# A change to a kernel

A Trainium2 kernel in raw Bass. Each change is traced through the code before it is run; then its result is given, and at the end why.

## The inputs

The reference program's inputs, by name, type and shape:

~~~text
L0_attn_x: float32 [4, 256, 256]
L0_attn_norm1_w: float32 [256]
L0_attn_left_W: float32 [256, 256]
L0_attn_left_b: float32 [256]
L0_attn_right_W: float32 [256, 256]
L0_attn_right_b: float32 [256]
L0_attn_conv_w: float32 [4, 256]
L0_attn_conv_b: float32 [256]
L0_attn_ga_W: float32 [256, 256]
L0_attn_ga_b: float32 [256]
L0_attn_gx_W: float32 [256, 256]
L0_attn_gx_b: float32 [256]
L0_attn_a_param: float32 [256]
L0_attn_out_W: float32 [256, 256]
L0_attn_out_b: float32 [256]
L0_attn_norm2_w: float32 [256]
L0_attn_up1_W: float32 [256, 768]
L0_attn_up1_b: float32 [768]
L0_attn_up2_W: float32 [256, 768]
L0_attn_up2_b: float32 [768]
L0_attn_down_W: float32 [768, 256]
L0_attn_down_b: float32 [256]
L0_ffn_gate_w: float32 [256, 8]
L0_ffn_w1: float32 [8, 256, 1024]
L0_ffn_b1: float32 [8, 1024]
L0_ffn_w2: float32 [8, 1024, 256]
L0_ffn_b2: float32 [8, 256]
L0_c: float32 [4, 256]
L0_wmod: float32 [256, 1536]
~~~

## The kernel

This version passes the check below. Parts that the changes do not touch are left out, as marked.

~~~python
from contextlib import ExitStack
import concourse.bass as bass
from concourse import mybir
ALU = mybir.AluOpType
ACT = mybir.ActivationFunctionType
F32 = mybir.dt.float32
F32R = mybir.dt.float32r
I32 = mybir.dt.int32
BF16 = mybir.dt.bfloat16
P = 128
HT = 512
CAP = 320
# ... lines 13 to 16 left out
        self.filled, self.drained, self.at, self.next = [0] * 8, [0] * 8, {}, 0
# ... lines 18 to 21 left out
        self.at[key] = (b, self.filled[b], self.drained[b])
# ... lines 23 to 26 left out
        self.at[key] = (bank, self.filled[bank], self.drained[bank])
class Steps:
    def __init__(self, engine, sem):
        self.engine, self.sem, self.n = engine, sem, 0
# ... lines 31 to 38 left out
def adaln_block(nc, I, out):
    B, S, D = I["L0_attn_x"].shape
    H = I["L0_attn_left_W"].shape[1]
    F = I["L0_attn_up1_W"].shape[1]
    _, E = I["L0_ffn_gate_w"].shape
    FE = I["L0_ffn_w1"].shape[2]
    T = B * S
    NH = T // HT
    TT = T // P
    TH = HT // P
    BH = HT // S
    KD, KH, KF, KE = D // P, H // P, F // P, FE // P
    TAPS = I["L0_attn_conv_w"].shape[0]
    PAD = TAPS - 1
    assert KD == 2 and KH == KD and KF == 6 and NH == 2 and BH == 2 and E == 8 and KE == 8
    EPACK = KD * FE
    assert KE * D == EPACK
    names = [("norm1_w", KD), ("left_b", KH), ("right_b", KH), ("conv_w", TAPS * KH), ("conv_b", KH),
             ("ga_b", KH), ("gx_b", KH), ("a_param", KH), ("out_b", KD), ("norm2_w", KD),
# ... lines 58 to 73 left out
    def take_side(side, hf):
        for m in range(KH):
# ... lines 76 to 81 left out
    def take_gates(hf):
        for m in range(KH):
# ... lines 84 to 128 left out
    order.take(("ms2", 1))
    take_up(0, 4)
    order.take(("rb2", 1), drains=2)
    for dt in range(KD):
        order.take(("xr", 1, dt))
    take_up(0, 5)
    order.take(("down", 0, 0), drains=2)
    take_up(1, 0)
    order.take(("down", 0, 1), drains=2)
    take_up(1, 1)
    take_x2t(0)
    order.take(("logits", 0))
    take_up(1, 2)
    take_up(1, 3)
    take_xh2(0)
    take_up(1, 4)
    take_h2t(0)
    order.take(("places", 0))
    take_up(1, 5)
    take_down(1)
    for p in range(2):
        order.take(("x2t", 1, p))
    order.take(("logits", 1))
    order.skip(1)
# ... lines 153 to 160 stand in the diff
    take_at(("h2t", 1, 0), 7)
    take_at(("h2t", 1, 1), 0)
    for j in range(4):
        order.loop(("s1", j), j)
        order.loop(("rest", j), 4 + j)
    ctx = ExitStack()
    with ctx:
        sem = lambda n: ctx.enter_context(nc.semaphore(n))
        bank = [ctx.enter_context(nc.psum_tensor(f"bank{b}", [P, HT], F32)) for b in range(8)]
        filled = [sem(f"bank_filled{b}") for b in range(8)]
        drained = [sem(f"bank_drained{b}") for b in range(8)]
        SA, CA, GA, SB, CB, GB = range(6)
        top = [(nc.sbuf_base + 31) // 32 * 32]
        def at(name, off, shape, dt=F32):
            return nc.alloc_sbuf_tensor_at(name, [P, *shape], dt, offset=off)
        def region(size):
            off = top[0]
            top[0] += (size + 31) // 32 * 32
            return off
        def new(name, shape, dt=F32):
            n = 4
            for s in shape:
                n *= s
            return at(name, region(n), shape, dt)
# ... lines 185 to 198 left out
        stat = new("stat", [TT, 6])
        mv = new("mv", [TT, 2])
        std = new("std", [TT])
        rstd = new("rstd", [TT])
# ... lines 203 to 205 left out
        earlier, all_ones = new("earlier", [P], BF16), new("all_ones", [P], BF16)
        sel_16 = new("sel_16", [TT, E], BF16)
        slot_base = new("slot_base", [E])
        overflow = new("overflow", [1], I32)
        slot_a, slot_b = new("slot_a", [TT], I32), new("slot_b", [TT], I32)
# ... lines 211 to 213 left out
        lru = new("lru", [8, KH])
        a_col = new("a_col", [KH])
        o_rt = top[0]
        rt = new("rt", [9, TT, E])
        b2_row = at("b2_row", o_rt, [D])
        assert D <= 4 * TT * E
# ... lines 220 to 235 left out
        NM = KD * F
        second = ["up1", "up2", "down"]
        o_wm = top[0]
        wm_hi, wm_lo = new("wm_hi", [3, NM], F32R), new("wm_lo", [3, NM], F32R)
        o_raw = region(3 * NM * 4)
        raw_m = at("raw_m", o_raw, [3, NM])
        o_x = region(TT * D * 4)
        x_tok, x2_tok = at("x_tok", o_x, [TT, D]), at("x2_tok", o_x, [TT, D])
        o_r1 = region(2 * KF * T * 4)
        TB = KD * T * 4
        u = at("u", o_r1, [KH, T])
        square = at("square", o_r1, [KD, T])
        xn = at("xn", o_r1 + TB, [KD, T])
        ui, gel, y_all = (at(n, o_r1 + k * TB, [KH, T]) for n, k in (("ui", 2), ("gel", 3), ("y_all", 4)))
# ... lines 250 to 259 left out
        xhat = at("xhat", o_t + 6 * HB, [TT, D])
        o_rbuf = region(max(4 * BH * (S + PAD), TT * DX) * 4)
# ... lines 262 to 276 left out
        acc = at("acc", o_xT, [TT, D])
# ... lines 278 to 286 left out
        h2_rows = at("h2_rows", o_rbuf, [TT, DX])
# ... lines 288 to 303 left out
        EARLY = 5
# ... lines 305 to 315 left out
        def y_bank(e, k):
            if e < E - 1:
                b, base, need = order.at[("rest", 2 + k % 2)]
# ... lines 319 to 327 left out
        x_in = [sem(f"x_in{h}") for h in range(NH)]
# ... lines 329 to 332 left out
        wm_hi_done, wm_lo_done = sem("wm_hi_done"), sem("wm_lo_done")
# ... lines 334 to 340 left out
        conv_done = sem("conv_done")
# ... lines 342 to 351 left out
        b2_step, b2_ready = sem("b2_step"), sem("b2_ready")
        cw_turned, cw_kept, cw_cleared = sem("cw_turned"), sem("cw_kept"), sem("cw_cleared")
        picks_done, numbered, gathered = sem("picks_done"), sem("numbered"), sem("gathered")
        marks_done, blank_done, blank_in = sem("marks_done"), sem("blank_done"), sem("blank_in")
# ... lines 356 to 358 left out
        a_scattered, b_scattered = [sem(f"a_scattered{t}") for t in range(TT)], [sem(f"b_scattered{t}") for t in range(TT)]
# ... lines 360 to 363 left out
        w1_hi_done, w1_lo_done, w2_hi_done, w2_lo_done = sem("w1_hi_done"), sem("w1_lo_done"), sem("w2_hi_done"), sem("w2_lo_done")
# ... lines 365 to 390 left out
        def _(sp):
# ... lines 392 to 395 left out
            def load_m(n):
                sp.dma_start(raw_m[:, n].rearrange("p (k n) -> p k n", k=KF if second[n] == "down" else KD),
# ... lines 398 to 410 left out
            sp.wait_ge(wm_hi_done, 3)
            sp.wait_ge(wm_lo_done, 2)
# ... lines 413 to 415 left out
            def load_w1(e):
                sp.dma_start(e_raw1[:].rearrange("p (e k n) -> p e k n", e=1, k=KD), w1v[:, bass.ds(e, 1)]).then_inc(raw1_in, 16)
            def load_w2(e):
                sp.dma_start(e_raw2[:].rearrange("p (e k n) -> p e k n", e=1, k=KE), w2v[:, bass.ds(e, 1)]).then_inc(raw2_in, 16)
            load_w1(0)
# ... lines 421 to 428 left out
                n = P if k < ST - 1 else LAST
                sp.dma_start(by_expert[:, k * P:k * P + n, D:DX].rearrange("e p d -> p e d"),
                             blank[0:n, k:k + 1, :].to_broadcast([n, E, EXTRA])).then_inc(blank_in, 16)
            sp.wait_ge(rows_filled, 16)
            sp.wait_ge(blank_in, 16 * ST)
            sp.wait_ge(gb_bounded, 1)
            sp.dma_start(gb_table, c_row[0:B, :]).then_inc(table_in, 16)
            sp.wait_ge(table_in, 16)
            sp.dma_start(gbb[:].rearrange("p b d -> p (b d)"),
                         gb_table.rearrange("(o b) d -> o (b d)", o=1).to_broadcast([P, B * D])).then_inc(gbb_in, 16)
            sp.wait_ge(w1_lo_done, 1)
            load_w1(1)
            ov = overflowed(sp)
            with sp.If(ov == 0):
                def rows_of(buf, e, room, last):
                    r = buf[e * room:e * room + CAP]
                    return r[0:whole].rearrange("(k p) d -> p k d", p=P), r[CAP - last:CAP].rearrange("(c o) d -> c o d", o=1)
                def load_x(e):
                    if e:
                        a, b = rows_of(x_rows[:, 0:D], e, T, P)
                        sp.dma_start(xe_tok[e % 2][:, 0:ST - 1, :], a).then_inc(xe_in[e % 2], 16)
                        sp.dma_start(xe_tok[e % 2][:, ST - 1:ST, :], b).then_inc(xe_in[e % 2], 16)
                    a, b = rows_of(x_rows[:, D:DX], e, T, LAST)
                    sp.dma_start(meta[:, e, 0:ST - 1, :], a).then_inc(meta_in[e], 16)
# ... lines 453 to 463 stand in the diff
                b5, turned, _ = order.at[("rest", 1)]
                for e in range(-1, E):
                    if e == 0:
                        sp.wait_ge(rest_done, TT // 2)
                        sp.dma_start(out_view, x2_tok[:]).then_inc(base_in, 16)
                    if e + 3 < E:
                        if e >= 0:
                            sp.wait_ge(filled[b5], turned + e + 1)
                        load_x(e + 3)
                    if 0 <= e and e + 3 < E:
                        sp.wait_ge(w1_lo_done, e + 3)
                        load_w1(e + 3)
                    if 0 <= e and e + 2 < E:
                        sp.wait_ge(w2_lo_done, e + 2)
                        load_w2(e + 2)
                for s in range(2):
                    sp.wait_ge(y_added[s], 16 * ST * (E // 2))
            with sp.Else():
                for t in range(TT):
                    sp.wait_ge(a_scattered[t], 16)
                    sp.wait_ge(b_scattered[t], 16)
                sp.wait_ge(w1_hi_done, 2)
                sp.wait_ge(w2_hi_done, 1)
                sp.wait_ge(w1_lo_done, 2)
                sp.wait_ge(w2_lo_done, 1)
                load_w1(0)
                load_w2(0)
                with sp.Fori(1, E) as e:
                    sp.wait_ge(e1_hi_done, e)
                    sp.wait_ge(e1_lo_done, e)
                    load_w1(e)
# ... lines 495 to 497 left out
                for hf in range(NH):
                    sp.wait_ge(acc_done, (hf + 1) * TH)
                    sp.dma_start(out_view[:, hf * TH:(hf + 1) * TH, :], acc[:, hf * TH:(hf + 1) * TH, :]).then_inc(stored, 16)
                sp.wait_ge(stored, 16 * NH)
        @block.tensor
        def _(pe):
            def begin(key):
                b, _, need = order.at[key]
                if need:
                    pe.wait_ge(drained[b], need)
                return b, bank[b]
# ... lines 509 to 513 left out
            def transposes(key, src, n, rows_, step=P):
                b, ps = begin(key)
# ... lines 516 to 518 left out
            def product(key, w, x, k, n=HT):
                b, ps = begin(key)
# ... lines 521 to 525 left out
            def mean_square(key, hf, n):
                b, ps = begin(key)
# ... lines 528 to 533 left out
            def spread(key, hf):
                b, ps = begin(key)
# ... lines 536 to 539 left out
            hs = [slice(h * HT, (h + 1) * HT) for h in range(NH)]
            def warm(key, n):
                b, ps = begin(key)
# ... lines 543 to 559 left out
            b, ps = begin("mod_a")
# ... lines 561 to 564 left out
            both_dt = [begin(("xh", 0, dt)) for dt in range(KD)]
# ... lines 566 to 580 left out
            def whole_product(key, n, m, x, hf):
                b, ps = begin(key)
# ... lines 583 to 587 left out
            def wm(n, k):
                w = [x[:, n].rearrange("p (k n) -> p k n", k=k) for x in (wm_hi, wm_lo)]
                return lambda m: lambda c: tuple(x[:, c, m * P:(m + 1) * P] for x in w)
            def split_of(hi, lo, hf):
                return lambda c: (hi[:, c, hs[hf]], lo[:, c, hs[hf]])
            def wm_ready(n):
                pe.wait_ge(wm_hi_done, n)
                pe.wait_ge(wm_lo_done, min(n, 2))
                if n > 2:
                    pe.wait_ge(down_lo_done, 1)
            def side(name, n, hf, ms=range(KH)):
# ... lines 599 to 601 left out
            def stay_busy(key, w, n):
                b, ps = begin(key)
# ... lines 604 to 611 left out
            def gates(hf):
                pe.wait_ge(conv_done, KH * (hf + 1))
                for g in range(2):
                    pe.wait_ge(a_in[2 + g], 16)
                for m in range(KH):
# ... lines 617 to 621 left out
            def out_products(hf):
                pe.wait_ge(y_done, KH * (hf + 1))
# ... lines 624 to 634 left out
            mod_bank, ps = begin("mod_b")
# ... lines 636 to 644 left out
            b, ps = begin("gb")
# ... lines 646 to 651 left out
            any_w = wm_hi[:, 0]
# ... lines 653 to 660 left out
            def down(hf, dts=range(KD), between=None):
                wm_ready(3)
                for dt in dts:
                    w, v = wm(2, KF)(dt), split_of(v_hi, v_lo, hf)
                    b, ps = begin(("down", hf, dt))
# ... lines 666 to 673 left out
            def to_tokens(key, hf, src):
                for p in range(2):
                    b, ps = begin((key, hf, p))
# ... lines 677 to 681 left out
            def x2_and_logits(hf, dt):
                def bank_of(key):
                    return begin(key) if dt == 0 else (order.at[key][0], bank[order.at[key][0]])
# ... lines 685 to 699 left out
            def xhat2_rows(q):
                b, ps = begin(("xh2", 1, q))
# ... lines 702 to 706 left out
            def h2_rows_of(q):
                until_drained(("xh2", 1, q), KD)
                b, ps = begin(("h2t", 1, q))
# ... lines 710 to 722 left out
            def places(hf):
# ... lines 724 to 726 left out
                b, ps = begin(("places", hf))
# ... lines 728 to 736 left out
            def turn_weights(hf):
                b, _, need = order.at[("rest", hf)]
# ... lines 739 to 748 left out
            def gather(hf, dt, j):
                t = hf * TH + j
                b = order.at[("x0", dt)][0]
                if dt == 0:
                    until_drained(("h2t", hf, j // 2))
                    pe.wait_ge(picks_done, t + 1)
                ins = nc.tensor.matmul(bank[b][:, 0:CAP], h2_rows[:, t, dt * P:(dt + 1) * P], picks[:, j, :],
                                       start=(t == 0), stop=(t == TT - 1))
                if t == TT - 1:
                    end(ins, b)
                if hf == 0 and dt == KD - 1 and j == TH - 1:
                    ins.then_inc(gathered, 1)
            w, x = wm(0, KD)(0), split_of(n_hi, n_lo, 0)
            b, ps = begin(("up1", 0, 0))
# ... lines 763 to 772 left out
            b, ps = begin("gate_sums")
# ... lines 774 to 776 left out
                                           start=(g == 0 and dt == 0), stop=(g == 1 and dt == KD - 1))
            end(ins, b)
            up(0, 1)
            up(0, 2)
            out_products(1)
            up(0, 3)
            x_blocks("xr", 0, x_tok)
            mean_square2(1)
            up(0, 4)
            spread2(1)
            x_blocks("xr", 1, x_tok)
            up(0, 5)
            down(0, [0])
            up(1, 0)
            down(0, [1])
            up(1, 1)
            for dt in range(KD):
                x2_and_logits(0, dt)
            up(1, 2)
            up(1, 3)
            xhat2_blocks(0)
            up(1, 4)
            h2_to_tokens(0)
            places(0)
# ... lines 801 to 809 stand in the diff
            xhat2_rows(0)
            gather(0, 1, 1)
            places(1)
            xhat2_rows(1)
            gather(0, 1, 2)
            h2_rows_of(0)
            gather(0, 1, 3)
            h2_rows_of(1)
            for dt in range(KD):
                for j in range(TH):
                    gather(1, dt, j)
            def all_experts():
                pe.wait_ge(h2_hi, NH * KD)
                pe.wait_ge(h2_lo, NH * KD)
                with pe.Fori(0, E) as e:
                    pe.wait_ge(e1_hi_done, e + 1)
                    pe.wait_ge(e1_lo_done, e + 1)
                    for n in range(NH * KE):
                        hf, f = n // KE, n % KE
                        b, _, need = order.at[("s1", n % 4)]
                        pe.wait_ge(drained[b], e * (NH * KE // 4) + need + n // 4)
                        for c in range(KD):
                            for t, (l, r) in enumerate(three([x[:, c, f * P:(f + 1) * P] for x in (e1_hi, e1_lo)], split_of(n_hi, n_lo, hf)(c))):
                                ins = nc.tensor.matmul(bank[b][:], l, r, start=(c == 0 and t == 0), stop=(c == KD - 1 and t == 2))
# ... lines 834 to 836 left out
                    for t8 in range(TT):
                        hf = t8 // TH
                        if t8 % TH == 0:
                            pe.wait_ge(eg_hi_done, e * NH * KE + (hf + 1) * KE)
                            pe.wait_ge(eg_lo_done, e * NH * KE + (hf + 1) * KE)
                        b, _, need = order.at[("rest", t8 % 4)]
                        pe.wait_ge(drained[b], e * (TT // 4) + need + t8 // 4)
# ... lines 844 to 855 left out
            def first_layer(e, at_f=None, between=None):
                s = e % 2
                pe.wait_ge(w1_hi_done, e + 1)
                pe.wait_ge(w1_lo_done, e + 1)
                def part(f, c):
                    b, _, need = order.at[("s1", f % 4)]
                    if c == 0:
                        pe.wait_ge(drained[b], e * (KE // 4) + need + f // 4)
                    for t, (l, r) in enumerate(three([w[s][:, c, f * P:(f + 1) * P] for w in (w1_hi, w1_lo)], (xe_hi[s][:, c, :], xe_lo[s][:, c, :]))):
                        ins = nc.tensor.matmul(bank[b][:, 0:CAP], l, r, start=(c == 0 and t == 0), stop=(c == KD - 1 and t == 2))
                    if c == KD - 1:
                        end(ins, b)
                for c in range(KD):
                    pe.wait_ge(xe_hi_done, e * KD + c + 1)
                    pe.wait_ge(xe_lo_done, e * KD + c + 1)
                    for f in range(KE // 2):
                        part(f, c)
                for f in range(KE // 2, KE):
                    if f == at_f:
                        between()
                    for c in range(KD):
                        part(f, c)
# ... lines 878 to 890 left out
                        bias(e, b, n, True)
                    for c in range(KE):
                        if e == 0 and k == 0:
                            pe.wait_ge(own_lo_done, c + 1)
                        if n < P:
                            if c:
                                nc.tensor.matmul(bank[b][0:n, 0:D], own_hi[s][:, c, k * P:k * P + n], w2_lo[s][:, c, :], start=False, stop=False)
                            ins = nc.tensor.matmul(bank[b][0:2 * n, 0:D], own[s][:, c, k * P:k * P + 2 * n], w2_hi[s][:, c, :], start=(c == 0), stop=(c == KE - 1))
                            if c == 0:
                                nc.tensor.matmul(bank[b][0:n, 0:D], own_hi[s][:, c, k * P:k * P + n], w2_lo[s][:, c, :], start=False, stop=False)
                                bias(e, b, n, False)
                            continue
                        for t, (l, r) in enumerate(three([g[s][:, c, k * P:k * P + n] for g in (own_hi, own_lo)], (w2_hi[s][:, c, :], w2_lo[s][:, c, :]))):
                            ins = nc.tensor.matmul(bank[b][0:n, 0:D], l, r, start=False, stop=(c == KE - 1 and t == 2))
                    end(ins, b)
            ov = overflowed(pe)
            with pe.If(ov == 0):
                for j in range(2):
                    b, _, need = order.at[("rest", j)]
                    pe.wait_ge(drained[b], need)
                def turn_of(e):
                    pe.wait_ge(xe_in[e % 2], 32 * ((e + 1) // 2))
                    turn(e % 2)
                first_layer(0)
# ... lines 915 to 922 stand in the diff
                    if e + 2 < E:
                        turn_of(e + 2)
                    second_layer(e, y_tiles(e))
            with pe.Else():
                pe.wait_ge(xe_lo_done, KD)
                pe.wait_ge(top_done, 2 * NH)
                for hf in range(NH):
                    turn_weights(hf)
                pe.wait_ge(cw_kept, 2 * NH)
                pe.wait_ge(b2_ready, 1)
                for i in range(TT // 2):
                    b, _, need = order.at[("s1", i)]
                    pe.wait_ge(drained[b], need)
                    second_bias(i)
                pe.wait_ge(bias_read, TT // 2)
                all_experts()
        @block.scalar
        def _(act):
            def full(key):
                b, n, _ = order.at[key]
                act.wait_ge(filled[b], n)
                return b, bank[b]
            def until_drained(key, times=1):
                b, _, before_ = order.at[key]
                act.wait_ge(drained[b], before_ + times)
            hs = [slice(h * HT, (h + 1) * HT) for h in range(NH)]
# ... lines 949 to 954 left out
            def m_hi(n):
                act.wait_ge(m_in[n], 16)
                nc.scalar.activation(wm_hi[:, n], raw_m[:, n], ACT.Copy).then_inc(wm_hi_done, 1)
            def ln_root(n):
                hf = (n - 1) % NH
# ... lines 960 to 996 left out
            def right(hf, m):
                n = hf * KH + m
# ... lines 999 to 1001 left out
                nc.scalar.activation(u[:, m, hs[hf]], ps[:], ACT.Identity, bias=lru[:, 7, m:m + 1],
                                     scale=C("conv_w", PAD * KH + m)).then_inc(drained[b], 1)
            def left(hf):
                for m in range(KH):
                    b, ps = full(("left", hf, m))
                    nc.scalar.activation(gel[:, m, hs[hf]], ps[:], ACT.Gelu, bias=C("left_b", m)).then_inc(drained[b], 1)
            def gate_functions(hf, m):
                for g, bias in enumerate(("ga_b", "gx_b")):
                    b, ps = full(("gate", hf, m, g))
                    nc.scalar.activation(tmp[:, 4 * g + hf * KH + m, :], ps[:], ACT.Sigmoid, bias=C(bias, m)).then_inc(drained[b], 1)
            def decays(hf, ms=range(KH)):
                for m in ms:
                    k = hf * KH + m
# ... lines 1015 to 1018 left out
            def roots(hf):
                for k in range(hf * KH, (hf + 1) * KH):
# ... lines 1021 to 1041 left out
            for m in range(KH):
# ... lines 1043 to 1051 left out
            act.wait_ge(y_done, KH)
# ... lines 1053 to 1097 left out
            def keep_weights(hf):
                act.wait_ge(cw_turned, hf + 1)
                for at_ in (0, 32):
                    nc.scalar.activation(cwT[at_:at_ + E, hs[hf]], bank[order.at[("rest", hf)][0]][0:E, :], ACT.Copy).then_inc(cw_kept, 1)
            def w1_hi_of(e):
                act.wait_ge(raw1_in, (e + 1) * 16)
                nc.scalar.activation(w1_hi[e % 2][:], e_raw1[:].rearrange("p (k n) -> p k n", k=KD), ACT.Copy).then_inc(w1_hi_done, 1)
# ... lines 1105 to 1107 left out
            for n in range(NH * KF):
# ... lines 1109 to 1118 left out
                if n == KF:
                    w1_hi_of(0)
# ... lines 1121 to 1129 left out
            v_hi_of(NH * KF - 1)
# ... lines 1131 to 1137 left out
            for dt in range(KD):
                b, ps = full(("x0", dt))
                nc.scalar.activation(xe_hi[0][:, dt, :], ps[:, 0:CAP], ACT.Copy).then_inc(xe_hi_done, 1)
                if dt == 0:
                    w1_hi_of(1)
            nc.scalar.activation(centred[:], centred[:], ACT.Gelu).then_inc(gelu_ready, 1)
            def all_experts():
                act.wait_ge(cw_cleared, 1)
                for hf in range(NH):
                    keep_weights(hf)
                act.wait_ge(bias_made, TT // 2)
                act.wait_ge(w1_lo_done, 2)
                act.wait_ge(w2_lo_done, 1)
                for hf in range(NH):
                    for dt in range(KD):
                        nc.scalar.activation(n_hi[:, dt, hs[hf]], hT[:, dt, hs[hf]], ACT.Copy).then_inc(h2_hi, 1)
                act.wait_ge(rest_done, TT)
                with act.Fori(0, E) as e:
# ... lines 1156 to 1159 left out
                    for n in range(NH * KE):
                        hf, f = n // KE, n % KE
                        b, base, before_ = order.at[("s1", n % 4)]
                        act.wait_ge(filled[b], e * (NH * KE // 4) + base + n // 4 + 1)
                        act.wait_ge(g_free, e * NH * KE + n + 1)
                        nc.scalar.activation(g_raw[:, n % 4, :], bank[b][:], ACT.Gelu,
                                             bias=b1_now[:, f:f + 1]).then_inc(drained[b], 1)
                        act.wait_ge(drained[b], e * (NH * KE // 4) + before_ + n // 4 + 1)
# ... lines 1168 to 1171 left out
            def x_hi(e):
                for dt in range(KD):
                    b, base, _ = order.at[("rest", dt)]
                    act.wait_ge(filled[b], e + base)
                    nc.scalar.activation(xe_hi[e % 2][:, dt, :], bank[b][:, 0:CAP], ACT.Copy).then_inc(xe_hi_done, 1)
# ... lines 1177 to 1179 left out
                g = e * KE + f
                if g >= 4:
                    act.wait_ge(own_lo_done, g - 3)
                nc.scalar.activation(own_raw[:, f % 4, :], bank[b][:, 0:CAP], ACT.Gelu, bias=b1c[:, g:g + 1]).then_inc(drained[b], 1)
            def own_hi_of(e, f):
                b, _, before_ = order.at[("s1", f % 4)]
                act.wait_ge(drained[b], e * (KE // 4) + before_ + f // 4 + 1)
                nc.scalar.activation(own_hi[e % 2][:, f, :], own_raw[:, f % 4, :], ACT.Copy).then_inc(own_hi_done, 1)
            def keep_low(e):
                k = ST - 1
                b, base, _ = y_bank(e, k)
                if e:
                    act.wait_ge(low_joined, e)
                act.wait_ge(filled[b], base + 1)
                nc.scalar.activation(low_rows[0:LAST, :], bank[b][LAST:2 * LAST, 0:D], ACT.Copy).then_inc(low_kept, 1)
            ov = overflowed(act)
            with act.If(ov == 0):
                def own_blocks(e, between=None):
                    for f in range(KE):
                        own_gelu(e, f)
                        if f:
                            own_hi_of(e, f - 1)
                        if between and f == EARLY:
                            between()
# ... lines 1204 to 1214 stand in the diff
                    own_blocks(e + 1)
                    if e + 2 < E:
                        x_hi(e + 2)
                        w1_hi_of(e + 2)
                    w2_hi_of(e + 1)
                keep_low(E - 2)
                keep_low(E - 1)
            with act.Else():
                all_experts()
        @block.vector
        def _(dve):
            st = Steps(dve, dve_step)
            def full(key):
                b, n, _ = order.at[key]
                dve.wait_ge(filled[b], n)
                return b, bank[b]
            def until_drained(key, times=1):
                b, _, before_ = order.at[key]
                dve.wait_ge(drained[b], before_ + times)
            hs = [slice(h * HT, (h + 1) * HT) for h in range(NH)]
            nc.vector.memset(all_ones[:], 1.0).then_inc(warm_ready, 1)
            nc.vector.memset(small[:, 0:1], 1.0).then_inc(consts_done, 1)
            nc.vector.memset(small[:, 1:2], 1e-5)
            nc.vector.memset(small[:, 2:3], 1e-8).then_inc(consts_done, 1)
# ... lines 1239 to 1261 left out
            def ln_apply(tile, dst, n, empties=None, first=0, each=None):
                hf = (n - 1) % NH
# ... lines 1264 to 1336 left out
            st.link(nc.vector.tensor_tensor(lru[:, 0, :], cols[:, row["right_b"]:row["right_b"] + KH],
                                            cols[:, row["conv_w"] + PAD * KH:row["conv_w"] + TAPS * KH], ALU.mult))
            nc.vector.tensor_tensor(lru[:, 7, :], lru[:, 0, :], cols[:, row["conv_b"]:row["conv_b"] + KH], ALU.add).then_inc(lru_done, 1)
# ... lines 1340 to 1344 left out
            def conv(n):
                hf, m = n // KH, n % KH
                until_drained(("right", hf, m), 2)
                for k in range(PAD):
                    ins = nc.vector.scalar_tensor_tensor(
                        out=u[:, m, hs[hf]].rearrange("p (b s) -> p b s", b=BH), in0=rbuf[:, n, :, k:k + S],
                        scalar=C("conv_w", k * KH + m), in1=u[:, m, hs[hf]].rearrange("p (b s) -> p b s", b=BH),
# ... lines 1352 to 1354 left out
                ins.then_inc(conv_done, 1)
            def right_of(m):
                n = KH + m
# ... lines 1358 to 1360 left out
                nc.vector.tensor_scalar(u[:, m, hs[1]], ps[:], C("conv_w", PAD * KH + m), lru[:, 7, m:m + 1],
# ... lines 1362 to 1370 left out
            def down_lo():
                dve.wait_ge(wm_hi_done, 3)
                nc.vector.tensor_tensor(wm_lo[:, 2], raw_m[:, 2], wm_hi[:, 2].bitcast(F32), ALU.subtract).then_inc(down_lo_done, 1)
# ... lines 1374 to 1379 left out
            def u_of(k):
                return ui[:, k % KH, hs[k // KH]]
            def inputs(hf):
                for k in range(hf * KH, (hf + 1) * KH):
                    until_drained(("gate", hf, k % KH, 1))
                    last = st.mark(nc.vector.tensor_tensor(u_of(k), u[:, k % KH, hs[k // KH]], tmp[:, 4 + k, :], ALU.mult))
                return last
            def recur(k):
# ... lines 1388 to 1395 left out
                until_drained(("left", k // KH, k % KH))
                nc.vector.tensor_tensor(y_all[:, k % KH, hs[k // KH]], gel[:, k % KH, hs[k // KH]], u_of(k), ALU.mult).then_inc(y_done, 1)
# ... lines 1398 to 1495 left out
            big, high, both = small[:, 24:24 + TT], small[:, 40:40 + TT], small[:, 48:48 + TT]
# ... lines 1497 to 1524 left out
            def slots(hf):
# ... lines 1526 to 1531 left out
                if hf == NH - 1:
# ... lines 1533 to 1540 left out
                if hf == NH - 1:
                    until_drained(("places", hf), 2)
                    nc.vector.tensor_scalar(overflow[:], most, float(CAP), None, ALU.is_gt).then_inc(overflow_done, 1)
            def w1_lo_of(e):
                dve.wait_ge(w1_hi_done, e + 1)
                nc.vector.tensor_tensor(w1_lo[e % 2][:], e_raw1[:].rearrange("p (k n) -> p k n", k=KD), w1_hi[e % 2][:].bitcast(F32),
                                        ALU.subtract).then_inc(w1_lo_done, 1)
            def w2_lo_of(e):
                dve.wait_ge(w2_hi_done, e + 1)
                nc.vector.tensor_tensor(w2_lo[e % 2][:], e_raw2[:].rearrange("p (k n) -> p k n", k=KE), w2_hi[e % 2][:].bitcast(F32),
                                        ALU.subtract).then_inc(w2_lo_done, 1)
# ... lines 1552 to 1559 left out
            def rest(i):
                hf, k = i // 2, i % 2
                if i == 0:
                    dve.wait_ge(gbb_in, 16)
                until_drained(("h2t", hf, k))
                until_drained(("x2t", hf, 1), 1 if hf else 2)
                st.link(nc.vector.tensor_tensor(bits[:], h2_rows[:, 2 * i:2 * i + 2, 0:D], gb_of(i), ALU.mult))
                nc.vector.tensor_tensor(x2_tok[:, 2 * i:2 * i + 2, :], x2_tok[:, 2 * i:2 * i + 2, :], bits[:], ALU.add).then_inc(rest_done, 1)
                dve.wait_ge(rest_done, i + 1)
            def gb_of(i):
                return gbb[:, 2 * i * P // S:2 * i * P // S + 1, :].to_broadcast([P, 2, D])
            def add_bias(i):
# ... lines 1572 to 1575 left out
                dve.wait_ge(rest_done, TT // 2 + i + 1)
# ... lines 1577 to 1581 left out
                    nc.vector.tensor_copy(gate_sums[:], ps[:, 0:2 * B * E].rearrange("p (g b e) -> p g b e", g=2, b=B)).then_inc(drained[b], 1)
                if n == 2:
                    x1_of(1)
                if n == 3:
                    rms_inverse(("ms2", 1), 1, 4)
                    down_lo()
                if n == 4:
                    rms_apply(("rb2", 1), 1, ("out", 1), "norm2_w")
                    rms_lo(("rb2", 1), 1, 2)
                if n == 5:
                    rest_ready[0] = rest_of_x2(0)
            x2_of(0, [0])
            rest_ready[1] = rest_of_x2(1)
            x2_of(0, [1])
            v_of(KF + 1)
            until_drained("gate_sums")
            x2_stats(0)
            second_norm(0)
            v_of(KF + 2)
            token_logits(0)
            v_of(KF + 3)
            choose(0)
            centre(0)
            v_of(KF + 4)
# ... lines 1606 to 1619 stand in the diff
            choose(1)
            centre(1)
            b, ps = full(("xh2", 1, 0))
            for dt in range(KD):
                nc.vector.tensor_scalar(hT[:, dt, BH * S:(BH + 1) * S], ps[:, dt * S:(dt + 1) * S], M(CB, dt, BH), M(SB, dt, BH), ALU.mult, ALU.add).then_inc(drained[b], 1)
            slots(1)
            weights(1)
            pick(1)
            w2_lo_of(0)
            for dt in range(KD):
                b, ps = full(("x0", dt))
                dve.wait_ge(xe_hi_done, dt + 1)
                nc.vector.tensor_tensor(xe_lo[0][:, dt, :], ps[:, 0:CAP], xe_hi[0][:, dt, :].bitcast(F32), ALU.subtract).then_inc(xe_lo_done, 1)
            w1_lo_of(1)
            at_branch = st.n
            ov = overflowed(dve)
            with dve.If(ov == 0):
                def x_lo(e):
                    for dt in range(KD):
                        b, base, _ = order.at[("rest", dt)]
                        dve.wait_ge(xe_hi_done, e * KD + dt + 1)
                        nc.vector.tensor_tensor(xe_lo[e % 2][:, dt, :], bank[b][:, 0:CAP], xe_hi[e % 2][:, dt, :].bitcast(F32), ALU.subtract).then_inc(xe_lo_done, 1)
                def own_lo_of(e, f):
                    dve.wait_ge(own_hi_done, e * KE + f + 1)
                    nc.vector.tensor_tensor(own_lo[e % 2][:, f, :], own_raw[:, f % 4, 0:whole], own_hi[e % 2][:, f, 0:whole].bitcast(F32), ALU.subtract)
                    nc.vector.tensor_tensor(own_tail[e % 2][:, f, :], own_raw[:, f % 4, whole:CAP], own_hi[e % 2][:, f, whole:CAP].bitcast(F32), ALU.subtract).then_inc(own_lo_done, 1)
                def keep_y(e, k):
                    n = P if k < ST - 1 else LAST
                    b, base, _ = y_bank(e, k)
                    if k == y_tiles(e)[0]:
                        if e >= 2:
                            dve.wait_ge(y_added[e % 2], 16 * ST * (e // 2))
                        dve.wait_ge(meta_in[e], 32)
                        dve.wait_ge(gb_in[e % 2], 16 * ST * (e // 2 + 1))
                    dve.wait_ge(filled[b], base + 1)
                    rows_of_y = bank[b][0:n, 0:D]
                    if n < P:
                        dve.wait_ge(low_kept, e + 1)
                        nc.vector.tensor_tensor(y_tok[e % 2][0:n, k, :], rows_of_y, low_rows[0:n, :], ALU.add).then_inc(low_joined, 1)
                        dve.wait_ge(low_joined, e + 1)
                        rows_of_y = y_tok[e % 2][0:n, k, :]
                    nc.vector.scalar_tensor_tensor(out=y_tok[e % 2][0:n, k, :], in0=rows_of_y, scalar=meta[0:n, e, k, e:e + 1],
# ... lines 1662 to 1680 stand in the diff
                            own_lo_of(e + 1, f)
                    if e + 2 < E:
                        x_lo(e + 2)
                    if e == E - 2:
                        keep_y(e, 0)
                        w2_lo_of(e + 1)
                        keep_y(e, 1)
                        keep_y(e, 2)
                        continue
                    if e == E - 1:
                        for k in y_tiles(e):
                            keep_y(e, k)
                        continue
                    keep_y(e, 0)
                    w1_lo_of(e + 2)
                    keep_y(e, 1)
                    w2_lo_of(e + 1)
                    keep_y(e, 2)
# ... lines 1699 to 1706 stand in the diff
                for hf in range(NH):
                    for dt in range(KD):
                        dve.wait_ge(h2_hi, hf * KD + dt + 1)
                        nc.vector.tensor_tensor(n_lo[:, dt, hs[hf]], hT[:, dt, hs[hf]], n_hi[:, dt, hs[hf]].bitcast(F32), ALU.subtract).then_inc(h2_lo, 1)
                with dve.Fori(0, E) as e:
                    for n in range(NH * KE):
                        hf, f = n // KE, n % KE
                        dve.wait_ge(eg_hi_done, e * NH * KE + n + 1)
                        nc.vector.tensor_tensor(g_lo[:, f, hs[hf]], g_raw[:, n % 4, :], g_hi[:, f, hs[hf]].bitcast(F32), ALU.subtract).then_inc(eg_lo_done, 1)
                        dve.wait_ge(eg_lo_done, e * NH * KE + n + 1)
                        dve.sem_inc(g_free, 1)
                    for t8 in range(TT):
                        b, base, before_ = order.at[("rest", t8 % 4)]
                        dve.wait_ge(filled[b], e * (TT // 4) + base + t8 // 4 + 1)
                        dve.wait_ge(acc_turn, e * TT + 1)
                        nc.vector.scalar_tensor_tensor(out=acc[:, t8, :], in0=bank[b][:, 0:D], scalar=h2_rows[:, t8, bass.ds(e + D, 1)],
                                                       in1=acc[:, t8, :], op0=ALU.mult, op1=ALU.add).then_inc(drained[b], 1)
                        dve.wait_ge(drained[b], e * (TT // 4) + before_ + t8 // 4 + 1)
                        dve.sem_inc(acc_turn, 1)
                for t in range(TT):
                    st.link(nc.vector.tensor_tensor(acc[:, t, :], acc[:, t, :], gbb[:, t * P // S, :], ALU.mult))
                    nc.vector.tensor_tensor(acc[:, t, :], acc[:, t, :], x2_tok[:, t, :], ALU.add).then_inc(acc_done, 1)
        @block.gpsimd
        def _(pool):
            hs = [slice(h * HT, (h + 1) * HT) for h in range(NH)]
            nc.gpsimd.memset(ident[:], 0.0).then_inc(ident_done, 1)
            pool.wait_ge(ident_done, 1)
            nc.gpsimd.affine_select(out=ident[:], in_=ident[:], compare_op=ALU.not_equal, fill=1.0, base=0,
                                    pattern=[[-1, P]], channel_multiplier=1).then_inc(ident_done, 1)
            load_vectors(pool, names[1:9:2], vec2_in)
            pool.wait_ge(sigmoid_done, 1)
            nc.gpsimd.tensor_tensor(c_row[0:B, :], c_row[0:B, :], c_sig[0:B, :], ALU.mult).then_inc(silu_done, 1)
            load_vectors(pool, names[9::2], vec2_in)
            nc.gpsimd.memset(earlier[:], 1.0).then_inc(consts2_done, 1)
            pool.wait_ge(consts2_done, 1)
            nc.gpsimd.affine_select(out=earlier[:], in_=earlier[:], compare_op=ALU.is_gt, fill=0.0, base=0,
                                    pattern=[[1, P]], channel_multiplier=-1).then_inc(consts2_done, 1)
            nc.gpsimd.memset(margin[:], -TIE).then_inc(pool_step, 1)
            pool.wait_ge(pool_step, 1)
            nc.gpsimd.affine_select(out=margin[:], in_=margin[:], compare_op=ALU.is_gt, fill=BELOW_TIE, base=0,
                                    pattern=[[1, E], [-1, E]], channel_multiplier=0).then_inc(ident_done, 1)
            nc.gpsimd.tensor_tensor(of_expert[:], ident[:, 0:E], ident[:, 32:32 + E], ALU.add).then_inc(b2_step, 1)
            nc.gpsimd.memset(b2_split[:].bitcast(F32), 0.0).then_inc(b2_step, 1)
            nc.gpsimd.memset(blank[:], 0.0).then_inc(blank_done, 1)
            pool.wait_ge(blank_done, 1)
            nc.gpsimd.iota(blank[:].bitcast(I32)[:, :, E:E + 1], [[P, ST], [1, 1]], base=T, channel_multiplier=1).then_inc(blank_done, 1)
            def until_drained(key, times=1):
                b, _, before_ = order.at[key]
# ... lines 1755 to 1760 stand in the diff
                pool.wait_ge(b2_step, 2 + k)
                nc.gpsimd.tensor_scalar(b2_split[at_:at_ + E, :], b2_row[at_:at_ + E, :], 1.0, None, ALU.mult).then_inc(b2_step, 1)
# ... lines 1763 to 1772 stand in the diff
            for n in range(NH * KF - 1):
                hf, m = n // KF, n % KF
                pool.wait_ge(v_hi_done, n + 1)
                lo(v_lo[:, m, hs[hf]], v_tile[n % 4], v_hi[:, m, hs[hf]], v_lo_done)
                if n == 0:
                    nc.gpsimd.iota(numbers[:], [[1, CAP]], base=1, channel_multiplier=0,
                                   allow_small_or_imprecise_dtypes=True).then_inc(numbered, 1)
            def scatter(t, slots_, done):
                nc.gpsimd.indirect_dma_start(x_rows, bass.IndirectOffsetOnAxis(ap=slots_[:, t:t + 1], axis=0), h2_rows[:, t, :], None).then_inc(done, 16)
            def to_experts(hf):
                pool.wait_ge(top_done, 2 * hf + 2)
                pool.wait_ge(slots_done, 2 * hf + 1)
                for j in range(TH):
                    until_drained(("h2t", hf, j // 2))
                    scatter(hf * TH + j, slot_a, a_scattered[hf * TH + j])
                pool.wait_ge(slots_done, 2 * hf + 2)
                for j in range(TH):
                    scatter(hf * TH + j, slot_b, b_scattered[hf * TH + j])
            pool.wait_ge(rows_filled, 16)
            pool.wait_ge(blank_in, 16 * ST)
            pool.wait_ge(marks_done, 2)
            to_experts(0)
            to_experts(1)
            pool.wait_ge(table_in, 16)
            pool.wait_ge(spare_in, 16)
            ov = overflowed(pool)
            with pool.If(ov == 0):
                spans = [(k, P if k < ST - 1 else LAST) for k in range(ST)]
                ids = meta[:].bitcast(I32)
                def gather_gb(e):
                    pool.wait_ge(meta_in[e], 32)
                    if e >= 2:
                        for j, per in ((2, 2), (3, 1)):
                            b, _, before_ = order.at[("rest", j)]
# ... lines 1807 to 1826 left out
            with pool.Else():
                pool.wait_ge(bias_made, TT // 2)
                with pool.Fori(0, E) as e:
                    pool.wait_ge(e1_hi_done, e + 1)
                    lo(e1_lo[:], e_raw1[:].rearrange("p (k n) -> p k n", k=KD), e1_hi[:], e1_lo_done)
                    pool.wait_ge(e2_hi_done, e + 1)
                    lo(e2_lo[:], e_raw2[:].rearrange("p (k n) -> p k n", k=KE), e2_hi[:], e2_lo_done)
# ... lines 1834 to 1848 left out
~~~

## The check

Each version is built for the chip and then run in the instruction-level simulator with its race detector on. The run must end, and the outputs must be finite and agree with the reference within bounds. A version can fail by a data race, a semaphore race, a deadlock, NaN or inf, wrong values, a read of memory that it has not written, or a refusal by the build. The simulator fills memory that was never written with NaN and refuses most reads of bytes that still belong to an earlier tile.

## Change 1, to the kernel above

~~~diff
--- before.py
+++ after.py
@@ -153,8 +153,8 @@
     first_bank = order.next
     def take_at(key, n, drains=1):
         order.take(key, drains=drains, bank=(first_bank + n) % 8)
-    take_at(("x0", 0), 3, 0)
-    take_at(("x0", 1), 1, 0)
+    take_at(("x0", 0), 1, 0)
+    take_at(("x0", 1), 3, 0)
     take_at(("xh2", 1, 0), 0, KD)
     take_at(("places", 1), 6, 2)
     take_at(("xh2", 1, 1), 2, KD)
@@ -453,11 +453,11 @@
                     sp.dma_start(meta[0:LAST, e, ST - 1:ST, :], b).then_inc(meta_in[e], 16)
                 sp.wait_ge(w2_lo_done, 1)
                 load_w2(1)
+                sp.wait_ge(w1_lo_done, 2)
+                load_w1(2)
                 for t in range(TT):
                     sp.wait_ge(a_scattered[t], 16)
                 load_x(0)
-                sp.wait_ge(w1_lo_done, 2)
-                load_w1(2)
                 for t in range(TT):
                     sp.wait_ge(b_scattered[t], 16)
                 load_x(1)
@@ -801,9 +801,10 @@
             up(1, 5)
             down(1, [0])
             down(1, [1], lambda: x2_and_logits(1, 0))
+            begin(("x0", 0))
+            gather(0, 0, 0)
             x2_and_logits(1, 1)
-            begin(("x0", 0))
-            for j in range(TH):
+            for j in range(1, TH):
                 gather(0, 0, j)
             begin(("x0", 1))
             gather(0, 1, 0)
@@ -915,8 +916,8 @@
                 pe.wait_ge(b2_ready, 1)
                 second_layer(0, range(ST - 1))
                 turn_of(1)
+                first_layer(1, EARLY, lambda: turn_of(2))
                 second_layer(0, [ST - 1])
-                first_layer(1, EARLY, lambda: turn_of(2))
                 for e in range(1, E):
                     if e + 1 < E:
                         first_layer(e + 1)
@@ -1204,11 +1205,11 @@
                     own_hi_of(e, KE - 1)
                 own_blocks(0)
                 w2_hi_of(1)
+                w1_hi_of(2)
                 x_hi(1)
+                own_blocks(1, lambda: x_hi(2))
                 act.wait_ge(rest_done, TT // 2)
                 keep_low(0)
-                w1_hi_of(2)
-                own_blocks(1, lambda: x_hi(2))
                 for e in range(1, E - 1):
                     if e >= 2:
                         keep_low(e - 1)
@@ -1606,14 +1607,12 @@
             weights(0)
             slots(0)
             v_of(KF + 5)
-            rest(0)
             dve.wait_ge(v_lo_done, NH * KF - 1)
             dve.wait_ge(v_hi_done, NH * KF)
             nc.vector.tensor_tensor(v_lo[:, KF - 1, hs[1]], v_tile[(NH * KF - 1) % 4], v_hi[:, KF - 1, hs[1]].bitcast(F32), ALU.subtract).then_inc(v_lo_done, 1)
             x2_of(1, [0])
             w1_lo_of(0)
             pick(0)
-            rest(1)
             x2_of(1, [1])
             x2_stats(1)
             token_logits(1)
@@ -1662,19 +1661,21 @@
                                                    in1=gb_rows[e % 2][0:n, k, :], op0=ALU.mult, op1=ALU.mult).then_inc(drained[b], 1)
                 for f in range(KE):
                     own_lo_of(0, f)
+                rest(0)
+                rest(1)
                 rest(2)
+                x_lo(1)
                 keep_y(0, 0)
                 rest(3)
                 keep_y(0, 1)
-                x_lo(1)
-                keep_y(0, 2)
-                w2_lo_of(1)
                 for f in range(KE):
                     if f == 2:
                         w1_lo_of(2)
                     if f == 4:
                         x_lo(2)
                     own_lo_of(1, f)
+                keep_y(0, 2)
+                w2_lo_of(1)
                 for e in range(1, E):
                     if e + 1 < E:
                         for f in range(KE):
@@ -1699,8 +1700,8 @@
             with dve.Else():
                 st.n = at_branch
                 nc.vector.memset(cwT[0:64, :], 0.0).then_inc(cw_cleared, 1)
-                rest(2)
-                rest(3)
+                for i in range(TT // 2):
+                    rest(i)
                 for i in range(TT // 2):
                     add_bias(i)
                 nc.vector.memset(acc[:], 0.0).then_inc(acc_turn, 1)
@@ -1755,6 +1756,10 @@
                 pool.wait_ge(drained[b], before_ + times)
             def lo(dst, whole, hi, done):
                 nc.gpsimd.tensor_tensor(dst, whole, hi.bitcast(F32), ALU.subtract).then_inc(done, 1)
+            for n in range(2):
+                pool.wait_ge(wm_hi_done, n + 1)
+                lo(wm_lo[:, n], raw_m[:, n], wm_hi[:, n], wm_lo_done)
+            pool.wait_ge(conv_done, NH * KH)
             pool.wait_ge(ffn_in, 16 * 4)
             pool.wait_ge(blank_done, 2)
             for k, at_ in enumerate((0, 32)):
@@ -1763,10 +1768,6 @@
             pool.wait_ge(b2_step, 4)
             lo(b2_split[32:32 + E, :], b2_row[32:32 + E, :], b2_split[32:32 + E, :], b2_ready)
             pool.wait_ge(b2_ready, 1)
-            for n in range(2):
-                pool.wait_ge(wm_hi_done, n + 1)
-                lo(wm_lo[:, n], raw_m[:, n], wm_hi[:, n], wm_lo_done)
-            pool.wait_ge(conv_done, NH * KH)
             marks = h2_rows[:].bitcast(I32)
             nc.gpsimd.iota(marks[:, :, D + E:D + E + 1], [[P, TT], [1, 1]], base=0, channel_multiplier=1).then_inc(marks_done, 1)
             nc.gpsimd.iota(marks[:, :, D + E + 1:DX], [[1, TT // (S // P)], [0, S // P]], base=0, channel_multiplier=0).then_inc(marks_done, 1)
~~~

### Trace

1. The hunks in diff order.
- Bank table: `("x0", 0)` goes from offset 3 to 1, `("x0", 1)` from 1 to 3, both with drains 0.
- SP: `load_w1(2)` moves ahead of the `a_scattered` waits (`e_raw1`, `raw1_in`).
- PE: `begin(("x0", 0))` and `gather(0, 0, 0)` move ahead of `x2_and_logits(1, 1)`.
- PE: `first_layer(1, ...)` moves ahead of `second_layer(0, [ST - 1])`.
- ACT: `w1_hi_of(2)` and `own_blocks(1)` move ahead of the `rest_done` wait and `keep_low(0)`.
- DVE: `rest(0)` and `rest(1)` move behind the branch; `x_lo(1)` moves earlier, `keep_y(0, 2)` and `w2_lo_of(1)` later.
- DVE Else: all four `rest(i)` run there.
- Pool: the `wm_lo` work and the `conv_done` wait move ahead of the b2 split.

2. Bank table, bank origins. Offsets count from `first_bank`. The takes just before it are up(1,5), `take_down(1)`, two x2t, one logits and a skip. Counting back gives skip at 7, logits at 6, x2t at 5 and 4, down(1,1) at 3, down(1,0) at 2, and the last up(1,5) bank at 1. So x0,0 now reuses an up(1,5) bank and x0,1 reuses that of down(1,1). `begin` waits for their earlier drains, so entering the banks is guarded.

3. Bank table, leaving the banks. Drains are 0, so `need` of a later user does not count the readers of x0. What holds a later writer off? ACT and DVE read x0,dt and raise `xe_hi_done` and `xe_lo_done` to dt+1. The first later writer is `first_layer(0)`. At c=0 it waits for `xe_hi_done` 1 and `xe_lo_done` 1, then `part(0..3, 0)` write banks 0, 1, 2, 3 through `("s1", f % 4)`. The value 2 is awaited only at c=1. Therefore x0,0 may sit anywhere, while x0,1 must sit in banks 4 to 7. The waits on `rest` 0 and 1 before it cover only counted drains, and `overflowed(pe)` depends on `slots(1)`, which DVE runs before it reads x0.

4. Which bank is x0,1? `first_bank` depends on takes in lines 84 to 128, which are left out. The passing code had x0,1 at offset 1, and by step 3 that must be in 4..7, so `first_bank` is 3, 4, 5 or 6. The new x0,1 bank is then 6, 7, 0 or 1. The last two are s1 banks: `part(0, 0)` or `part(1, 0)` would write with start=True while ACT and DVE still have x0,1 to read.

5. Does the layout favour one pair? With 3, the late h2t(1,0) and h2t(1,1) fall in banks 2 and 3. With 4 they fall in 3 and 4. With 5 they fall in 4 and 5, exactly the `rest` 0 and 1 banks awaited explicitly before `first_layer(0)`, and banks 0 to 3 hold only x0,0 and places(1). With 6 they fall in 5 and 6. The old choice of offset 3 for the first x0 and 1 for the second also reverses the natural order of availability, which makes sense if offset 3 is an s1 bank. This points to 5 or 6 but does not prove it.

6. SP. `load_w1(2)` waits `w1_lo_done` 2, raised by `w1_lo_of(1)` before DVE branches. That instruction needs `w1_hi_done` 2, so both readers of `e_raw1` are finished. Nothing behind it feeds `w1_lo_of(1)`. Closed.

7. Early gather. `gather(0, 0, 0)` waits h2t(0,0) drained and `picks_done` 1. DVE runs `pick(0)` before `x2_of(1, [1])`, and PE has already issued down(1,1) and `x2_and_logits(1, 0)`. With x0,0 in the up(1,5) bank, `begin` does not need `x2_of(1, [1])`. The open x0 group is at offset 1 and the x2t/logits groups at 4 to 6, so no `start` clears another's bits. No cycle.

8. PE reorder. `second_layer(0, range(2))` fills `rest` 2 and 3, then turn 1 and `first_layer(1)`. Its `xe_lo_done` 4 comes from `x_lo(1)`, now ahead of `keep_y(0, 0)`. `part(4)` needs `own_gelu(1, 0)`, which waits `own_lo_done` 5; expert 0 gave 8. `own_gelu(1, 4)` needs 9 from `own_lo_of(1, 0)`, after `keep_y(0, 1)`, whose bank is already filled. `own_gelu(1, 5)` needs 10, before DVE's f=4 stop at `x_lo(2)`. PE issues turn 2 before `part(5)`, and ACT takes `x_hi(2)` after `own_gelu(1, 5)`. No cycle; the last tile follows, then `keep_low(0)` and `keep_y(0, 2)`.

9. Buffers under that reorder. `w1_hi_of(2)` writes `w1_hi[0]` after `own_blocks(0)` saw all eight s1 fills, so PE has finished reading. `w1_lo_of(2)` waits `w1_hi_done` 3, which carries that order. The late second-layer tile reads parity 0 of own and w2; `own_blocks(1)` writes parity 1, and `own_blocks(2)` comes after `keep_low(0)` has waited for that tile. Closed. Whether `own_hi[1]` overlays `bits` is in omitted lines.

10. `rest`. `rest_done` still reaches 4 on both sides: ACT and SP wait for 4, and `add_bias` for 5 to 8. `bits` is guarded by the link and by `wait_ge(rest_done, i + 1)`. `st.n = at_branch` restores the step count for Else. Closed as far as printed.

11. Pool. `b2_row` overlays `rt` and is now read after `conv_done`. Could `token_logits(0)` or `choose(0)` write `rt` first? `v_of(KF + 2)` comes earlier on DVE and reuses a `v_tile` of four, which needs `v_lo_done`; Pool raises that only after `pool.wait_ge(b2_ready, 1)`. The wait in `v_of` is omitted, but the reuse requires it. The marks iota still follows `conv_done`. No cycle: nothing printed before the convolutions waits for `b2_ready`.

12. Weighing. The bank swap leaves something open. It removes the placement that let `first_layer(0)` begin on `xe_lo_done` 1 while x0,1 was unread. If `first_bank` is 5 or 6, which the layout suggests, PE writes an s1 bank against ACT and DVE reads with nothing ordering them. The Trainium skill's PSUM page makes TensorE writing and another engine reading one bank and quadrant a collision. That would be reported before any wrong value. With 3 or 4 the version would pass. The forecast leans to the race.

Verdict before the run: it fails with a data race (chance of passing: 40 in 100).

### Result

The version passed the check. It also gave the right result on a Trainium2 chip.

## Why change 1 passed

A near version failed with a data race:

~~~text
RaceCondition: Serialization hazard (Pool instruction with Q7 core 0 writing SBUF partitions 32-47 then Pool instruction with Q7 core 2 writing SBUF partitions 32-47): the earlier instruction is Pool instruction #27 and engine Pool is only synchronized with Pool instructions through #26 when the current instruction issues; two Q7 cores both reading, or both writing, the same 16 SBUF partitions at the same time can corrupt data and hang the Pool engine (seen on trn2 hardware). Make the Pool engine wait for the earlier instruction's completion before it issues the current one.
Earlier instruction:
[cut]
~~~

From that version to this one:

~~~diff
--- before.py
+++ after.py
@@ -1768,4 +1768,5 @@
             pool.wait_ge(b2_step, 4)
             lo(b2_split[32:32 + E, :], b2_row[32:32 + E, :], b2_split[32:32 + E, :], b2_ready)
+            pool.wait_ge(b2_ready, 1)
             marks = h2_rows[:].bitcast(I32)
             nc.gpsimd.iota(marks[:, :, D + E:D + E + 1], [[P, TT], [1, 1]], base=0, channel_multiplier=1).then_inc(marks_done, 1)
~~~

The easiest place to break is the Pool sequence that now stands side by side. `lo(b2_split[32:32 + E, :], b2_row[32:32 + E, :], b2_split[32:32 + E, :], b2_ready)` starts at partition 32, so Q7 core 0 serves partitions 32-47. The next Pool compute instruction is the first `nc.gpsimd.iota(marks[...])`, on all partitions from 0, where core 2 serves 32-47. The bytes differ; the partitions do not.

The line that keeps them apart is `pool.wait_ge(b2_ready, 1)`. The near version lacks only that line, and its message names core 0 writing 32-47, then core 2 writing 32-47, with Pool synchronized only through #26 while the earlier instruction is #27. `b2_ready` is raised by this `lo` alone, and the added wait on it removes the fault, so the earlier instruction is this `lo`; the later one, by the printed order, is the first iota.

The rule comes from the message: two Q7 cores may not both read or both write the same 16 partitions at once. The GPSIMD page adds that consecutive Pool instructions are no barrier between cores.

Before the change the same wait stood in front of the first `wm_lo` instruction, also a full-partition one. Moving that loop and the `conv_done` wait ahead leaves `b2_ready` as the only printed wait between the new neighbours. At the loop's new end, the start-32 copy of b2 is preceded by the wait for `b2_step` 3, met by the start-0 copy after the `wm_lo` work.

The trace in hindsight. Step 5 went wrong. It says the layout "points to 5 or 6" from where the h2t banks fall and a guess about which x0 is ready first, though step 3's own condition left 3 and 4 open. It also says that with 5 "banks 0 to 3 hold only x0,0 and places(1)". Among the `take_at` keys that is true of the old placement only, and the step does not say so: with 5 the new `take_at(("x0", 0), 1, 0)` gives bank 6 and `take_at(("x0", 1), 3, 0)` bank 0. Step 12 then turned a preference into a forecast of a data race. Four values stood, two of them safe, so no race followed from the steps. If step 3's reading is right, the pass fits a `first_bank` of 3 or 4; no run prints it.

Step 2 also states the banks of down(1) as counted, without marking `take_down` as assumed.

Step 11 checked `pool.wait_ge(b2_ready, 1)` for cycles and the reuse of `b2_row`, but never asked which core serves partition 32 in the `lo` and in the iota. The operands `b2_split[32:32 + E, :]` and `marks[:, :, ...]` showed it before the run.

To carry over. When Pool work is moved so that an instruction starting at partition 32 stands next to one starting at partition 0, check for a wait on the earlier one's completion, even if they share no bytes. A bank placement left open by the printed code is not evidence of a race.
